# Per-buffer landing semaphores for the alternating row buffers of the first-phase gather windows

A Trainium2 kernel in raw Bass, reviewed for correctness before it was run.

## The reference

~~~python
import numpy as np
import jax
import jax.numpy as jnp
def _softmax(x, axis=-1):
    return jax.nn.softmax(x, axis=axis)
def _gelu(x):
    return jax.nn.gelu(x, approximate=True)
def _silu(x):
    return jax.nn.silu(x)
def _sigmoid(x):
    return jax.nn.sigmoid(x)
def _layernorm(x, axis=-1, eps=1e-05):
    m = jnp.mean(x, axis=axis, keepdims=True)
    v = jnp.var(x, axis=axis, keepdims=True)
    return (x - m) / jnp.sqrt(v + eps)
def _scatter_add(tgt, idx, src, axis=0):
    return tgt.at[idx].add(src)
def _segment_sum(src, seg, n):
    return jax.ops.segment_sum(src, seg, n)
kernel_name = 'mk_gnn_resnorm_d1_gnn_r16_9d0d69'
def setup_inputs(seed: int=0):
    np.random.seed(seed)
    _w = jnp.asarray
    def _rec_inputs():
        import jax
        import jax.numpy as jnp
        _gk = jax.random.key(seed)
        x = -0.0003713 + 1 * jax.random.normal(jax.random.fold_in(_gk, 1), (6250, 256), jnp.float32)
        src = jax.random.randint(jax.random.fold_in(_gk, 2), (100000,), 0, 6250, jnp.int32)
        dst = jax.random.randint(jax.random.fold_in(_gk, 3), (100000,), 0, 6250, jnp.int32)
        _o = jnp.argsort(dst, stable=True)
        src = src[_o]
        dst = dst[_o]
        return (x, src, dst)
    x, src, dst = _rec_inputs()
    def _L0_gnn_setup():
        import jax, jax.numpy as jnp
        import numpy as np
        N_NODES = 3125
        def _gcn_layer(h_in, W, b, src, dst, norm_edge, n_nodes):
            h = h_in @ W
            msg = h[src] * norm_edge[:, None]
            agg = jax.ops.segment_sum(msg, dst, num_segments=n_nodes)
            return agg + b
        key = jax.random.key(seed)
        ks = jax.random.split(key, 8)
        n, c_in, c_out = (N_NODES, 256, 256)
        hid = 2 * c_out
        E = 50000
        x = jax.random.normal(ks[0], (n, c_in), dtype=jnp.float32)
        edge_index = jax.random.randint(ks[1], (2, E), 0, n, dtype=jnp.int64)
        def glorot(k, fan_in, fan_out):
            s = jnp.sqrt(6.0 / (fan_in + fan_out)).astype(jnp.float32)
            return jax.random.uniform(k, (fan_in, fan_out), jnp.float32, -s, s)
        return {'x': x, 'edge_index': edge_index, 'W1': glorot(ks[2], c_in, hid), 'b1': jnp.zeros((hid,), jnp.float32), 'W2': glorot(ks[3], hid, hid), 'b2': jnp.zeros((hid,), jnp.float32), 'W3': glorot(ks[4], hid, c_out), 'b3': jnp.zeros((c_out,), jnp.float32)}
    _L0_gnn_all = _L0_gnn_setup()
    _L0_gnn_in = {k: v for k, v in _L0_gnn_all.items() if k in ('W1', 'b1', 'W2', 'b2', 'W3', 'b3')}
    del _L0_gnn_all
    return {'x': x, 'src': src, 'dst': dst, 'L0_gnn_W1': _L0_gnn_in['W1'], 'L0_gnn_b1': _L0_gnn_in['b1'], 'L0_gnn_W2': _L0_gnn_in['W2'], 'L0_gnn_b2': _L0_gnn_in['b2'], 'L0_gnn_W3': _L0_gnn_in['W3'], 'L0_gnn_b3': _L0_gnn_in['b3']}
def reference(x, src, dst, L0_gnn_W1, L0_gnn_b1, L0_gnn_W2, L0_gnn_b2, L0_gnn_W3, L0_gnn_b3):
    import jax
    import jax.numpy as jnp
    def _L0_gnn_ref(x, edge_index, W1, b1, W2, b2, W3, b3):
        import jax, jax.numpy as jnp
        import numpy as np
        N_NODES = 3125
        def _gcn_layer(h_in, W, b, src, dst, norm_edge, n_nodes):
            h = h_in @ W
            msg = h[src] * norm_edge[:, None]
            agg = jax.ops.segment_sum(msg, dst, num_segments=n_nodes)
            return agg + b
        n = x.shape[0]
        loops = jnp.arange(n, dtype=edge_index.dtype)
        src = jnp.concatenate([edge_index[0], loops])
        dst = jnp.concatenate([edge_index[1], loops])
        deg = jax.ops.segment_sum(jnp.ones_like(dst, dtype=x.dtype), dst, num_segments=n)
        dinv = jnp.where(deg > 0, jax.lax.rsqrt(deg), 0.0)
        norm_edge = dinv[src] * dinv[dst]
        h = x
        for W, b in ((W1, b1), (W2, b2), (W3, b3)):
            h = jax.nn.relu(_gcn_layer(h, W, b, src, dst, norm_edge, n))
        return h
    edge_index = jnp.stack([src, dst])
    x = _layernorm(x + _L0_gnn_ref(x, edge_index, L0_gnn_W1, L0_gnn_b1, L0_gnn_W2, L0_gnn_b2, L0_gnn_W3, L0_gnn_b3), axis=-1)
    return x
_drawn_inputs = setup_inputs
def setup_inputs(seed=0):
    import zlib
    import numpy as np
    out = dict(_drawn_inputs(seed))
    spreads = {'L0_gnn_b1': (0.0, 0.267), 'L0_gnn_b2': (0.0, 0.1), 'L0_gnn_b3': (0.0, 0.1)}
    factors = {'L0_gnn_W1': 8.0}
    for name, (base, spread) in spreads.items():
        noise = np.random.default_rng([zlib.crc32(name.encode()), seed]).standard_normal(out[name].shape)
        drawn = base * np.exp(spread * noise) if base else spread * noise
        out[name] = jnp.asarray(drawn.astype(out[name].dtype))
    for name, factor in factors.items():
        out[name] = (out[name] * factor).astype(out[name].dtype)
    return out
~~~

## The kernel before

This version failed with a semaphore race:

~~~text
SemaphoreRace: Pool (I-2262) increments semaphore 156:landed1 from 64 to 80 and is not ordered after PE (I-11649)'s wait for it >= 64, which can be met by Pool (I-2152) (incremented it to 48), Pool (I-2155) (incremented it to 64) and also by Pool (I-2155) (incremented it to 64) and this update: on hardware the wait may pass after either.
~~~

Parts that the change does not touch are left out, as marked.

~~~python
from contextlib import ExitStack
import concourse.bass as bass
from concourse import mybir
from concourse.alu_op_type import AluOpType as ALU
F32 = mybir.dt.float32
BF16 = mybir.dt.bfloat16
F32R = mybir.dt.float32r
I32 = mybir.dt.int32
ACT = mybir.ActivationFunctionType
AX = mybir.AxisListType
P = 128
SLOTS = 18
FRONT = 9
GROUPS = [range(0, 1), range(1, 3), range(3, 6), range(6, 9), range(9, 12), range(12, 15), range(15, 18)]
SURE = 16
STAY = 12
USED = 4
ORDER = [*range(0, SURE - 1), *range(SURE, SLOTS), SURE - 1]
HOT_DVE = 32
HOT_ACT = 4
HALF = 64
SIDE = 4
HOT = HOT_DVE + HOT_ACT
LAST_PLACES = [(1, 2, 4), (3, 5, 5), (5, 9, 12)]
BIG = 1 << 20
DENSE_1 = 10
DENSE = 28
QUAD = 4
PARTS = 3
NONE = 255
PAIRS = 8
PIECES = [(0, 13), (13, 25), (25, 37), (37, 49)]
LN_EPS = 1e-5
def gnn_program(nc, x, src, dst, W1, b1, W2, b2, W3, b3, out):
    N, C = x.shape
    E = src.shape[0]
    HID = W1.shape[1]
    T = -(-N // P)
    LAST = N - (T - 1) * P
    CH = -(-E // P)
    RA = -(-CH // P)
    COLS = RA * P
    WHOLE = E // P
    REST = E - WHOLE * P
    SWEEP = -(-CH // SLOTS)
    HALVES = 2 * T
    LATE = (T - 1) * P
    KC, KH = C // P, HID // P
    WIDTH = [C, HID, C]
    HSTEPS = -(-CH // (2 * HOT))
    XG = 7
    XSTEPS = T // XG
    GATHER = T - DENSE
    CHUNKS = DENSE * P // (P * QUAD)
    SPAN = P * QUAD // HALF
    PER_HALF = HALF // QUAD
    QUADS = T * QUAD
    GATHER_1 = T - DENSE_1
    PER = 3
    MACRO = GATHER_1 - PER * DENSE_1
    WINDOWS = [0, GATHER_1, GATHER_1 + T]
    SHIFTS = [64, 32, 16, 8, 4, 2, 1]
    X_BY = [(0, 1), (0, 2), (1, 1), (0, 3), (1, 2), (0, 4), (1, 3)]
# ... lines 64 to 70 left out
    GROUP, DENSE_OF = 3, 4
# ... lines 72 to 74 left out
    ROUND, STARTS = 14, (0, 3, 5, 7, 10, 12)
    ROUNDS = (DENSE - DENSE_1) // len(STARTS)
    assert ROUNDS * len(STARTS) == DENSE - DENSE_1 and ROUNDS * ROUND < T - 6 and len(STARTS) % 2 == 0 and ROUND % 2 == 0
    ctx = ExitStack()
    with ctx:
        def sb(name, shape, dt=F32):
            return ctx.enter_context(nc.sbuf_tensor(name, shape, dt))
        def sem(name):
            return ctx.enter_context(nc.semaphore(name))
        table = [nc.dram_tensor(f"table{i}", (T * P, w), F32).ap() for i, w in enumerate(WIDTH)]
        table_parts = [nc.dram_tensor("table0_parts", (T * P, PARTS * C), BF16).ap()]
        places = nc.dram_tensor("places", (P, P), I32).ap()
        keys = nc.dram_tensor("keys", (COLS + 1, 2 * P), I32).ap()
        built = nc.dram_tensor("built", (DENSE * P, T * P), BF16).ap()
# ... lines 89 to 109 left out
        with nc.sbuf_tensor("rows_r", [P, SLOTS * HID], F32R) as rows_r:
            pass
        rows_flat = sb("rows", [P, SLOTS * HID])
        RING = PIECES[0][1]
        ring = [rows_r[:, SLOTS * C + b * RING * P:SLOTS * C + (b + 1) * RING * P].rearrange("p (h d) -> p h d", d=P) for b in range(2)]
        assert SLOTS * C + 2 * RING * P <= SLOTS * HID and all(hi_h - lo_h <= RING for lo_h, hi_h in PIECES)
        rows = rows_flat[:, :].rearrange("p (k w) -> p k w", w=HID)
        rows_of = [rows, rows, rows_flat[:, 0:SLOTS * C].rearrange("p (k w) -> p k w", w=C)]
        post = sb("post", [P, 2 * HID])
        src_f = post[:, 0:COLS]
# ... lines 120 to 125 left out
        with nc.sbuf_tensor("pairs_r", [P, 2, T, C], F32R) as pairs_r:
# ... lines 127 to 135 left out
        HOT_WORDS = (HALF + HALVES) * HOT_DVE // 2
        works = made_tiles[:, :].bitcast(F32)
        work = [works[:, i * HOT_WORDS:(i + 1) * HOT_WORDS] for i in range(2)]
        ASIDE = 5
# ... lines 140 to 213 left out
        eps = sb("eps", [P, 1])
        idx = sb("idx", [P, 2, SLOTS], I32)
        acc = sb("acc", [P, HID])
        agg, aggT = post[:, 0:HID], post[:, HID:2 * HID]
# ... lines 218 to 227 left out
        ps_acc = ctx.enter_context(nc.psum_tensor("ps_acc", [P, HID], F32))
        ps_T = ctx.enter_context(nc.psum_tensor("ps_T", [P, HID], F32))
        ps_h = ctx.enter_context(nc.psum_tensor("ps_h", [P, 512], F32))
        ps_o = ctx.enter_context(nc.psum_tensor("ps_o", [P, HID], F32))
        ps_e = [ctx.enter_context(nc.psum_tensor(f"ps_e{i}", [P, 512], F32)) for i in range(2)]
        ps_d = ctx.enter_context(nc.psum_tensor("ps_d", [P, 512], F32))
        ps_l = ctx.enter_context(nc.psum_tensor("ps_l", [P, 512], F32))
# ... lines 235 to 277 left out
        control_done = sem("control_done")
        dinv_done = sem("dinv_done")
        wide_in = sem("wide_in")
        place_done = sem("place_done")
        place_out = sem("place_out")
        here_done = sem("here_done")
        src_dinv_spread = sem("src_dinv_spread")
        src_dinv_done = sem("src_dinv_done")
        front_scaled = sem("front_scaled")
        back_scaled = sem("back_scaled")
        late_made = sem("late_made")
        late_summed = sem("late_summed")
        x_scaled = [sem("x_scaled_v"), sem("x_scaled_a")]
        table0_out = sem("table0_out")
        pool_step = sem("pool_step")
        act_step = sem("act_step")
        dve_step = sem("dve_step")
        idx_ready = sem("idx_ready")
        front_ready = sem("front_ready")
        back_ready = sem("back_ready")
        landed = [sem(f"landed{g}") for g in range(len(GROUPS))]
        opened = sem("opened")
        slots_used = sem("slots_used")
        window_done = sem("window_done")
        sum_taken = sem("sum_taken")
        own_in = sem("own_in")
        res_in = sem("res_in")
        acc_used = sem("acc_used")
        agg_ready = sem("agg_ready")
        turned = sem("turned")
        aggT_ready = sem("aggT_ready")
        h_done = sem("h_done")
        hT_ready = sem("hT_ready")
        o_done = sem("o_done")
        made_ready = sem("made_ready")
        made_free = sem("made_free")
        stored = sem("stored")
        y_step = sem("y_step")
        var_ready = sem("var_ready")
        sd_ready = sem("sd_ready")
        y_ready = sem("y_ready")
        y3_free = sem("y3_free")
        y_stored = sem("y_stored")
# ... lines 321 to 351 left out
        X_UNITS = [(47 - 2 * i, 2, False) for i in range(22)] + [(3, 2, True), (1, 2, True), (0, 1, True)]
        X_DONE = [0, 0, 0, 3, 7, 13, 19, len(X_UNITS)]
        assert T == 49 and ASIDE == 5 and len(X_DONE) <= MACRO
        FIRST_OF = P - SLOTS
        assert WHOLE >= FIRST_OF and FIRST_OF >= SLOTS
        block = ctx.enter_context(nc.Block())
        def nth(phase, t):
            return phase * T + t
        def nth_of_windows(phase, t):
            return WINDOWS[phase] + t
        def flow_of_dense(k):
            return MACRO + PER + (PER + 1) * k
        def flow_in(m, b):
            return flow_of_dense(m - 1) + (b if b > 0 else -1)
        def tile_of_dense(k):
            return GATHER_1 - 1 + k
        def flow_of_last():
            return T - 2
        def half_in(o):
            for u, start in enumerate(STARTS):
                if o - start in (0, 1):
                    return u, o - start
        def complete_in(o):
            return STARTS.index(o - 2) if o - 2 in STARTS else None
        PAIRS_OF = [(0, 12), (12, 24), (24, 32), (32, 40), (40, 46), (46, T)]
        def place_of(q, layer_1):
            if layer_1:
                return q + DENSE - DENSE_1 - 1
            return DENSE - 1 if isinstance(q, int) and q == DENSE_1 else q - DENSE_1 - 1
        def nth_window(phase, t, per, w):
            return (phase * T + t) * per + w
        def of_gather(g, b):
            return (GROUP + DENSE_OF) * g + 2 * b + 1
        def of_dense(g, d):
            return (GROUP + DENSE_OF) * g + 2 * d
        @block.sync
        def _(sp):
# ... lines 389 to 433 left out
            for g in range(XSTEPS):
                by, nth_of = X_BY[g]
                sp.wait_ge(x_scaled[by], nth_of)
                sp.dma_start(table[0][g * XG * P:(g + 1) * XG * P, :].rearrange("(t p) c -> p t c", p=P),
                             xs[:, g * XG:(g + 1) * XG, :]).then_inc(table0_out, 16)
            def phases(per):
                for phase in range(3):
                    width = WIDTH[phase]
                    if phase == 0:
                        sp.wait_ge(table0_out, 16 * XSTEPS)
# ... lines 444 to 452 left out
                    def store(t, s):
                        sp.wait_ge(made_ready, s + 1)
                        its = made[:, 0:WIDTH[phase + 1]]
                        if phase == 1 and per == 1:
                            its = whole[:, bass.ds(t, 1), :].rearrange("p a c -> p (a c)")
# ... lines 458 to 496 left out
                    def macro(m, of):
                        for b in range(PER):
                            t = MACRO + PER * m + b
                            pieces = (m, place_of(m, True), of, 2 * b) if b < 2 else ()
                            if b == 1 and not (isinstance(m, int) and m == 0):
                                own_rows(t)
                                store_built(*pieces)
                                store(tile_of_dense(m - 1), flow_of_dense(m - 1))
                                store(t - 1, flow_in(m, b))
                                store_built(*pieces[0:3], pieces[3] + 1)
                            elif isinstance(m, int) and m == DENSE_1 - 1 and b == PER - 1:
                                rows_and_store(T - 1, flow_in(m, b), n=t)
                            else:
                                rows_and_store(t, t - 1 if isinstance(m, int) and m == 0 else flow_in(m, b), *pieces)
                    own_rows(0)
                    if phase < 2 and per > 1:
# ... lines 513 to 515 left out
                    elif phase == 0:
                        rows_and_store(1, 0)
                        for t in range(2, len(X_DONE)):
                            rows_and_store(t, t - 1)
                            for u in range(X_DONE[t - 1], X_DONE[t]):
                                store_x_parts(u)
                        with sp.Fori(len(X_DONE), MACRO) as t:
                            rows_and_store(t, t - 1)
                        macro(0, 0)
# ... lines 525 to 599 left out
        def _(pool):
# ... lines 601 to 606 left out
            for k in range(SLOTS):
                g = next(i for i, s in enumerate(GROUPS) if k in s)
                pool.indirect_dma_start(
                    out=rows[:, k, 0:C], out_offset=None, in_=x[:, :],
                    in_offset=bass.IndirectOffsetOnAxis(ap=srcT[:, k:k + 1], axis=0)).then_inc(landed[g], 16)
            pool.wait_ge(wide_in, 16)
            pool.wait_ge(ident_done, 1)
            nc.gpsimd.tensor_scalar(is_here[:, 0, :, :], src_wide[:, 0, :, :], row_f[:, 0:1], None, ALU.is_equal).then_inc(here_done, 1)
            pool.wait_ge(first_kept, 1)
            first_at = pool.value_load(first_base[0:1, 0:1], min_val=0, max_val=FIRST_OF)
            nc.gpsimd.tensor_copy(idx_ahead[:, :], srcT[:, bass.ds(first_at, SLOTS)]).then_inc(ahead_set, 1)
            pool.wait_ge(ahead_set, 1)
            for k in range(1, SLOTS):
                pool.indirect_dma_start(
                    out=rows_by[1][:, k, :], out_offset=None, in_=x[:, :],
                    in_offset=bass.IndirectOffsetOnAxis(ap=idx_ahead[:, k:k + 1], axis=0)).then_inc(ahead_in, 16)
            pool.wait_ge(wide_ahead_in, 16)
            nc.gpsimd.tensor_scalar(is_here[:, 1, :, :], src_wide[:, 1, :, :], row_f[:, 0:1], None, ALU.is_equal).then_inc(here_done, 1)
            def gather(phase, k, of, nodes=T * P, in_parts=False, by=0):
                to, its = rows_of[phase][:, k, 0:WIDTH[phase]], table[phase]
                if by:
                    to = rows_by[1][:, k, :]
                if in_parts:
                    to, its = rows_parts[:, k, :], table_parts[phase]
                g = next(i for i, s in enumerate(GROUPS) if k in s)
                pool.indirect_dma_start(
                    out=to, out_offset=None, in_=its[0:nodes, :],
                    in_offset=bass.IndirectOffsetOnAxis(ap=idx[:, of, k:k + 1], axis=0)).then_inc(landed[g], 16)
            def gather_if(need, phase, k, of, at_least, in_parts, by=0):
                g = next(i for i, s in enumerate(GROUPS) if k in s)
                with pool.If(need >= at_least):
                    gather(phase, k, of, in_parts=in_parts, by=by)
                with pool.Else():
                    pool.inc_swdge_sem([landed[g]], [16])
            def window(phase, v, of, need, nodes=T * P, in_parts=False, afresh=False, by=None):
                back = 1 if by is None else 2
                pool.wait_ge(idx_ready, v)
                pool.wait_ge(opened, v + 1 - back)
                pool.sem_inc(pool_step, 1)
                if need is None or afresh:
                    gather(phase, 0, of, nodes, in_parts, by or 0)
                else:
                    gather_if(need, phase, 0, of, SLOTS, in_parts, by or 0)
                for g in range(1, USED + 1):
                    pool.wait_ge(slots_used, (v - back) * USED + g)
                    pool.sem_inc(pool_step, 1)
                    for k in GROUPS[g]:
                        gather(phase, k, of, nodes, in_parts, by or 0)
                pool.wait_ge(opened, v + 2 - back)
                pool.sem_inc(pool_step, 1)
                for k in range(STAY, SLOTS):
                    if need is None or k < SURE:
                        gather(phase, k, of, nodes, in_parts, by or 0)
                    else:
                        gather_if(need, phase, k, of, k, in_parts, by or 0)
            pool.wait_ge(keys_out, 16 * 2)
            pool.wait_ge(key_rows_done, 1)
            for c in range(CHUNKS):
                pool.indirect_dma_start(
                    out=kw[:, c, :], out_offset=None, in_=keys[:, :],
                    in_offset=bass.IndirectOffsetOnAxis(ap=key_rows[:, c:c + 1], axis=0)).then_inc(kw_in, 16)
            def one_window():
                for phase in range(3):
# ... lines 670 to 678 left out
                    def two(i, alternate=False, us=range(2)):
                        for u in us:
                            t = 2 * i + u + 1
                            need = pool.value_load(need_i[0:1, bass.ds(t, 1)], min_val=0, max_val=99)
                            window(phase, nth_of_windows(phase, t), (WINDOWS[phase] + u + 1) % 2, need,
                                   in_parts=phase == 0 and first_parts, by=(u + 1) % 2 if alternate else None)
                    if phase == 0:
                        first_parts = False
                        two(0, True, range(1, 2))
                        with pool.Fori(1, MACRO // 2) as i:
                            two(i, True)
                        first_parts = True
                        pool.wait_ge(x_parts_stored, 16 * len(X_UNITS))
                        pool.sem_inc(pool_step, 1)
                        need = pool.value_load(need_i[0:1, MACRO:MACRO + 1], min_val=0, max_val=99)
                        window(0, MACRO, 1, need, in_parts=True, afresh=True)
                        need = pool.value_load(need_i[0:1, MACRO + 1:MACRO + 2], min_val=0, max_val=99)
                        window(0, MACRO + 1, 0, need, in_parts=True)
                        with pool.Fori(MACRO // 2 + 1, GATHER_1 // 2 - 1) as i:
                            two(i)
                        t = GATHER_1 - 2
                        need = pool.value_load(need_i[0:1, t:t + 1], min_val=0, max_val=99)
                        window(0, t, t % 2, need, in_parts=True)
                        need = pool.value_load(need_i[0:1, T - 1:T], min_val=0, max_val=99)
                        window(0, GATHER_1 - 1, (GATHER_1 - 1) % 2, need, in_parts=True, afresh=True)
                    else:
                        with pool.Fori(0, (GATHER_1, T, GATHER)[phase] // 2) as i:
# ... lines 706 to 728 left out
        def _(v_):
# ... lines 730 to 765 left out
            with v_.Fori(0, HSTEPS) as i:
                for b in range(2):
                    v_.wait_ge(hot_used, 2 * i + b + 1)
                    c0 = (2 * i + b) * HOT
                    def aside(of, wide):
                        return of[:, bass.ds(c0, HOT_DVE)].rearrange("p (k c) -> p k c", c=SIDE).unsqueeze(2).broadcast_to(
                            [P, HOT_DVE // SIDE, wide, SIDE])
                    v.tensor_tensor(hot_v[b][:, :, 0:HALF, :],
# ... lines 774 to 814 left out
            def indices(base, of):
                v.tensor_copy(idx[:, of, :], srcT[:, bass.ds(base, SLOTS)]).then_inc(idx_ready, 1)
            def prepare(n, t, base, part, to=sel):
                if not isinstance(n, int) or n > 0:
                    if part == 0:
                        v_.wait_ge(slots_used, n * USED - 1)
# ... lines 821 to 843 left out
            for g, group in enumerate(GROUPS):
                if group[0] < FRONT:
                    v_.wait_ge(landed[g], 16 * len(group))
            v.tensor_tensor(rows[:, 0:FRONT, 0:C], rows[:, 0:FRONT, 0:C],
                            src_dinv[:, 0:FRONT].unsqueeze(2).broadcast_to([P, FRONT, C]), ALU.mult).then_inc(front_scaled, 1)
# ... lines 849 to 889 left out
            def prepare_early(n, part, to=sel):
# ... lines 891 to 895 left out
                v.tensor_tensor(to[:, k:k + FRONT, :], numbers.unsqueeze(1).broadcast_to([P, FRONT, P]),
                                early_dst[:, k:k + FRONT].unsqueeze(2).broadcast_to([P, FRONT, P]),
                                ALU.is_equal).then_inc((front_ready, back_ready)[part], 1)
            def take_sum(phase, n, tile, first, ps=ps_acc):
                v_.wait_ge(window_done, n + 1)
                if first:
                    v_.wait_ge(own_in, 16 * (tile + 1))
                w = WIDTH[phase]
                v.tensor_tensor(acc[:, 0:w], ps[:, 0:w], acc[:, 0:w], ALU.add).then_inc(sum_taken, 1)
            def normalize(acc_, t, used, used_to, res_, res_in_, n, seq, y3_, y3_free_, ready):
                v.scalar_tensor_tensor(y1[:, :], acc_, dinv[:, bass.ds(t, 1)], b3b[:, :], ALU.mult, ALU.add).then_inc(used, 1)
# ... lines 907 to 967 left out
            def one_window():
                def steady(phase, t, odd, hots=None, whole=None, units=None, last=False, in_parts=False, tile=None, next_tile=None, dense=None, given=False, with_late=False):
                    n = nth_of_windows(phase, t)
                    t, next_tile = t if tile is None else tile, t + 1 if next_tile is None else next_tile
# ... lines 972 to 990 left out
                    elif phase < 2:
                        v.tensor_copy(idx[:, 1 - odd, :], early_src[:, :]).then_inc(idx_ready, 1)
                    prepare(n, t, base, 1, sel_parts if in_parts else sel)
                def to_next(phase):
# ... lines 995 to 1125 left out
        def _(act):
# ... lines 1127 to 1162 left out
            for k in range(FRONT, SLOTS):
                for g, group in enumerate(GROUPS):
                    if k == group[0]:
                        act.wait_ge(landed[g], 16 * len(group))
                ins = nc.scalar.activation(rows[:, k, 0:C], rows[:, k, 0:C], ACT.Copy, scale=src_dinv[:, k:k + 1])
            ins.then_inc(back_scaled, 1)
# ... lines 1169 to 1178 left out
            def scale_dense(k, s):
# ... lines 1180 to 1183 left out
                act.sem_inc(dense_1_free, 1)
            def relu_T(ps, bias, m):
                nc.scalar.activation(hT[:, m * P:(m + 1) * P], ps, ACT.Relu,
                                     bias=bias[:, m:m + 1]).then_inc(hT_ready, 1)
# ... lines 1188 to 1237 left out
            def load_blocks(j, into, piece):
                lo_h, hi_h = PIECES[piece]
                act.dma_start(blocks[into][:, lo_h:hi_h, :].rearrange("p h d -> p (h d)"),
                              built[bass.ds(j * P, P), lo_h * P:hi_h * P]).then_inc(blocks_in[into], 16)
            def widen(g, x, more=True):
                d, piece = divmod(x, len(PIECES))
                lo_h, hi_h = PIECES[piece]
# ... lines 1245 to 1256 left out
            def one_window():
# ... lines 1258 to 1270 left out
                def first_macro():
                    for b in range(PER):
                        t = MACRO - 1 + b
                        part = b - (PER - 2)
                        tile(0, t, t, t, 1, (2 + part, 0, 1, part) if part >= 0 else None)
                def macro(m, turn, of, build):
                    for b in range(PER):
                        t = MACRO - 1 + PER * m + b
                        s = flow_in(m, b)
                        part = b - (PER - 2)
# ... lines 1281 to 1383 left out
        def _(pe):
# ... lines 1385 to 1404 left out
            with pe.Fori(0, HSTEPS) as i:
                for b in range(2):
                    n = 2 * i + b + 1
                    def add(place, tile):
                        return mm(ps_d[0:HALF, 0:HALVES], place, tile, start=False, stop=False, skip_group_check=True)
                    pe.wait_ge(hot_made_v, n)
                    for c in range(HOT_DVE):
# ... lines 1412 to 1442 left out
            first_rows(ps_d[:, 0:CHUNKS], end_mask)
            pe.wait_ge(counts_in, 1)
            mm(ps_d[:, 0:T + 3], ones[:, :], counts[:, :], start=True, stop=True).then_inc(counts_done, 1)
            spread_dinv(1, (ps_T, ps_l))
            def add_slot(to, phase, k, first, in_parts, start, stop, by=0):
                if in_parts:
                    row = rows_parts[:, k, :] if first is None else first
                    for i in range(PARTS):
                        ins = mm(to[:, 0:C], sel_parts[:, k, :], row[:, i * C:(i + 1) * C], start=start and i == 0,
                                 stop=stop and i == PARTS - 1)
                    return ins
                w = WIDTH[phase]
                row = rows_by[1][:, k, :] if by else rows_of[phase][:, k, 0:w]
                return mm(to[:, 0:w], sel[:, k, :], row if first is None else first, start=start, stop=stop)
            def slots(phase, n, ks, first, need=None, beside=None, ps=None, in_parts=False, by=0, landings=None):
                landings = n + 1 if landings is None else landings
                to = ps_acc if ps is None else ps
                for k in ks:
                    if beside is not None:
                        beside(k)
                    for g, s in enumerate(GROUPS):
                        if k == next(o for o in ORDER if o in s):
                            pe.wait_ge(landed[g], 16 * len(s) * landings)
                    if k == 0:
                        pe.wait_ge(front_ready, n + 1)
                        pe.wait_ge(sum_taken, n + 1 if ps is None else n)
                    if k == FRONT:
                        pe.wait_ge(back_ready, n + 1)
                    if need is not None and k >= SURE:
                        with pe.If(need >= k):
                            add_slot(to, phase, k, None, in_parts, False, False, by)
                        continue
                    ins = add_slot(to, phase, k, first if k == 0 else None, in_parts, k == 0, k == ORDER[-1], by)
                    if k == 0:
                        ins.then_inc(opened, 1)
                    if k in [s[-1] for s in GROUPS[1:USED + 1]]:
                        ins.then_inc(slots_used, 1)
                    if k == ORDER[-1]:
                        ins.then_inc(window_done, 1)
            def turn(phase, s, of=agg, at=0):
                pe.wait_ge(agg_ready, s + 1)
                for m in range(WIDTH[phase] // P):
                    ins = nc.tensor.transpose(ps_T[:, at + m * P:at + (m + 1) * P], of[:, m * P:(m + 1) * P], ident[:, :])
                ins.then_inc(turned, 1)
# ... lines 1487 to 1493 left out
            def product(phase, s):
                w = WIDTH[phase + 1]
                wt = w2 if phase == 0 else w3
                for m in range(KH):
# ... lines 1498 to 1525 left out
                        if h == lo_h:
                            pe.wait_ge(widened, len(PIECES) * (DENSE_OF * g + d) + piece + 1)
                        counts_of = ring[piece % 2][:, h - lo_h, :]
                        end = h == hi_h - 1
                if first and d == 0 and h in [t0 for t0, _ in PAIRS_OF]:
                    pe.wait_ge(pairs_ready, [t0 for t0, _ in PAIRS_OF].index(h) + 1)
                mm(ps_dense[into], counts_of, high_r[:, h, :], start=(h == 0), stop=False)
                ins = mm(ps_dense[into], counts_of, low_r[:, h, :], start=False, stop=(h == T - 1))
                if end:
                    ins.then_inc(dense_piece, 1)
            def dense_1(k, of, hs):
                for h in hs:
                    if h == 0:
                        pe.wait_ge(self_added, k + 1)
                        pe.wait_ge(x_parts, 1)
                        pe.wait_ge(dense_1_free, k + 1)
                    for i in range(PARTS):
                        ins = mm(ps_dense_1, making[of][:, h, :], parts[:, h, i, :], start=(h == 0 and i == 0),
                                 stop=(h == T - 1 and i == PARTS - 1))
                    if h == T - 1:
                        ins.then_inc(dense_1_done, 1)
            def one_window():
                def steady(phase, t, places, beside=None, s=None, ps=None, in_parts=False, afresh=False, tile=None):
                    n = nth_of_windows(phase, t)
                    if s is None:
                        s = nth(phase, t - 1)
                    need = pe.value_load(need_i[0:1, bass.ds(t if tile is None else tile, 1)], min_val=0, max_val=99)
                    if afresh:
                        first = rows_parts[:, 0, :]
                    else:
                        at = pe.value_load(slot0_i[0:1, bass.ds(t, 1)], min_val=0, max_val=SLOTS - 1)
                        its = rows_parts if in_parts else rows_of[phase][:, :, 0:WIDTH[phase]]
                        if phase == 0 and isinstance(t, int) and t < MACRO:
                            its = rows_by[1 - t % 2]
                        first = its[:, bass.ds(at, 1), :].rearrange("p a w -> p (a w)")
                    at_turn, at_hidden, at_product = places
                    by = t % 2 if phase == 0 and isinstance(t, int) and t < MACRO else 0
                    more = (in_parts, by, n)
                    slots(phase, n, ORDER[0:at_turn], first, None, beside, ps, *more)
                    if phase < 2:
                        turn(phase, s)
                    slots(phase, n, ORDER[at_turn:at_hidden], None, need, beside, ps, *more)
                    if phase == 0:
                        hidden(s)
                    slots(phase, n, ORDER[at_hidden:at_product], None, need, beside, ps, *more)
                    if phase < 2:
                        product(phase, s)
                    slots(phase, n, ORDER[at_product:], None, need, beside, ps, *more)
                def building(i, start=1):
                    def beside(k):
                        at = ORDER.index(k)
                        if start <= at < start + PAIRS:
                            build(i, at - start)
                    return beside
                def with_dense(g, b, first=False):
                    def beside(k):
                        u = SLOTS * b + ORDER.index(k)
                        n = SLOTS * GROUP
                        for at in range(u * DENSE_OF * T // n, (u + 1) * DENSE_OF * T // n):
                            d, h = divmod(at, T)
                            dense(g, d, h, first)
                    return beside
                def first_window(phase, beside=None):
                    n = nth_of_windows(phase, 0)
                    ps = ps_sums[n % 2]
                    slots(phase, n, ORDER[:-1], rows_of[phase][:, 0, 0:WIDTH[phase]], None, beside, ps, landings=n)
                    if phase == 1:
                        pe.wait_ge(made_ready, nth(phase, 0))
                    else:
                        pe.wait_ge(late_ready, 1)
                    mm(ps[:, 0:WIDTH[phase]], late[:, :], made[:, 0:WIDTH[phase]], start=False, stop=False)
                    slots(phase, n, ORDER[-1:], None, None, beside, ps, landings=n)
                PLACES = [(5, 9, 12), (5, 9, SLOTS)]
                pe.wait_ge(front_scaled, 2)
                pe.wait_ge(back_scaled, 2)
                for t in range(1, 4):
                    steady(0, t, PLACES[0])
                turn_keys()
                for t in range(4, MACRO - 2):
                    steady(0, t, PLACES[0])
                for part in range(2):
                    steady(0, MACRO - 2 + part, PLACES[0], building(part))
                pe.wait_ge(late_made, 1)
                pe.wait_ge(pair_kept, 2 * PAIRS + 2)
                for k in range(SLOTS):
                    ins = mm(ps_l[:, 0:P], late_hot[:, k, :], first_hot[:, k, :], start=(k == 0), stop=(k == SLOTS - 1))
                ins.then_inc(late_summed, 1)
                DENSE_CUTS, LAST_CUTS = [0, 11, 29, T], [0, 18, T, T]
                def macro(m, of, builds=True):
                    first = isinstance(m, int) and m == 0
                    for b in range(PER):
                        lo_h, hi_h = (DENSE_CUTS if builds else LAST_CUTS)[b:b + 2]
                        final = not builds and b == PER - 1
                        start = SLOTS // 2 if b == 0 else 0
                        places = (2, 4, 7) if final else (7, 10, 13) if b == 1 and not first else PLACES[0]
                        s = None if first else flow_in(m, b)
                        def beside(k):
                            at = ORDER.index(k)
                            if not first and b == 0 and at == 11:
                                turn(0, s + 1, agg_1, C)
# ... lines 1626 to 1640 left out
                            if at >= start:
                                n, wide = hi_h - lo_h, SLOTS - start
                                dense_1(m, of, range(lo_h + (at - start) * n // wide, lo_h + (at - start + 1) * n // wide))
                        steady(0, MACRO + PER * m + b, places, beside, s, in_parts=True, afresh=first and b == 0 or final,
                               tile=T - 1 if final else None)
                macro(0, 0)
# ... lines 1647 to 1654 left out
                with pe.Fori(0, ROUNDS) as i:
                    for o in range(ROUND):
                        half = half_in(o)
                        steady(1, ROUND * i + o + 1, PLACES[1],
                               building(2 * (DENSE_1 + len(STARTS) * i + half[0]) + half[1]) if half is not None else None,
                               ps=ps_sums[(WINDOWS[1] + o + 1) % 2])
                left = ROUND * ROUNDS + 1
                with pe.Fori(0, (T - 1 - left) // 2) as i:
                    for u in range(2):
                        steady(1, left + 2 * i + u, PLACES[1], ps=ps_sums[(WINDOWS[1] + left + u) % 2])
                for t in range(left + (T - 1 - left) // 2 * 2, T):
                    steady(1, t, LAST_PLACES[1] if t == T - 1 else PLACES[1], ps=ps_sums[(WINDOWS[1] + t) % 2])
                turn(1, nth(1, T - 1))
                product(1, nth(1, T - 1))
                def window_of(g, b, odd, first=False):
                    steady(2, GROUP * g + b, LAST_PLACES[2], with_dense(g, b, first), ps=ps_sums[odd])
                first_window(2, with_dense(0, 0, True))
                for b in range(1, GROUP):
# ... lines 1673 to 1677 left out
            def sweeps():
                def rest(phase, t, w0):
                    with pe.Fori(w0, SWEEP) as w:
                        slots(phase, nth_window(phase, t, SWEEP, w), ORDER, rows_of[phase][:, 0, 0:WIDTH[phase]])
                    if phase < 2:
                        turn(phase, nth(phase, t))
# ... lines 1684 to 1691 left out
            pe.wait_ge(back_scaled, 1)
            slots(0, 0, ORDER, rows[:, 0, 0:C])
            pe.wait_ge(control_done, 1)
            pe.wait_ge(weights_in, 16 * 6)
# ... lines 1696 to 1700 left out
_INS = ['x', 'src', 'dst', 'L0_gnn_W1', 'L0_gnn_b1', 'L0_gnn_W2', 'L0_gnn_b2', 'L0_gnn_W3', 'L0_gnn_b3']
def kernel(**inputs):
# ... lines 1703 to 1708 left out
    for name in _INS:
        a = _np.ascontiguousarray(inputs[name])
        arrays[f"in_{name}_dram"] = a
        args.append(nc.dram_tensor(f"in_{name}_dram", a.shape, _mybir.dt.from_np(a.dtype), kind="ExternalInput").ap())
    out = nc.dram_tensor("out_0_dram", inputs["x"].shape, _mybir.dt.float32, kind="ExternalOutput").ap()
    gnn_program(nc, *args, out)
    r = _run(nc, [arrays], core_ids=[0])
    return r.results[0]["out_0_dram"]
~~~

## The change

In the first phase, windows 2 to 8 gather alternately into two row buffers, so Pool may run two windows ahead of TensorE. The change gives the odd buffer its own set of landing semaphores, `landed_odd`, beside `landed`. Each gather signals the set of the buffer it fills, and TensorE waits on that same set. A helper, `rounds_of`, turns a window number into the buffer and the number of landings that buffer must have had, across all three phases.

~~~diff
--- before.py
+++ after.py
@@ -295,8 +295,10 @@
         idx_ready = sem("idx_ready")
         front_ready = sem("front_ready")
         back_ready = sem("back_ready")
         landed = [sem(f"landed{g}") for g in range(len(GROUPS))]
+        landed_odd = [sem(f"landed_odd{g}") for g in range(len(GROUPS))]
+        landed_by = [landed, landed_odd]
         opened = sem("opened")
         slots_used = sem("slots_used")
         window_done = sem("window_done")
         sum_taken = sem("sum_taken")
@@ -630,15 +632,15 @@
                     to, its = rows_parts[:, k, :], table_parts[phase]
                 g = next(i for i, s in enumerate(GROUPS) if k in s)
                 pool.indirect_dma_start(
                     out=to, out_offset=None, in_=its[0:nodes, :],
-                    in_offset=bass.IndirectOffsetOnAxis(ap=idx[:, of, k:k + 1], axis=0)).then_inc(landed[g], 16)
+                    in_offset=bass.IndirectOffsetOnAxis(ap=idx[:, of, k:k + 1], axis=0)).then_inc(landed_by[by][g], 16)
             def gather_if(need, phase, k, of, at_least, in_parts, by=0):
                 g = next(i for i, s in enumerate(GROUPS) if k in s)
                 with pool.If(need >= at_least):
                     gather(phase, k, of, in_parts=in_parts, by=by)
                 with pool.Else():
-                    pool.inc_swdge_sem([landed[g]], [16])
+                    pool.inc_swdge_sem([landed_by[by][g]], [16])
             def window(phase, v, of, need, nodes=T * P, in_parts=False, afresh=False, by=None):
                 back = 1 if by is None else 2
                 pool.wait_ge(idx_ready, v)
                 pool.wait_ge(opened, v + 1 - back)
@@ -1460,10 +1462,10 @@
                 for k in ks:
                     if beside is not None:
                         beside(k)
                     for g, s in enumerate(GROUPS):
-                        if k == next(o for o in ORDER if o in s):
-                            pe.wait_ge(landed[g], 16 * len(s) * landings)
+                        if k == next(o for o in ORDER if o in s) and not (isinstance(landings, int) and landings == 0):
+                            pe.wait_ge(landed_by[by][g], 16 * len(s) * landings)
                     if k == 0:
                         pe.wait_ge(front_ready, n + 1)
                         pe.wait_ge(sum_taken, n + 1 if ps is None else n)
                     if k == FRONT:
@@ -1543,8 +1545,12 @@
                         ins = mm(ps_dense_1, making[of][:, h, :], parts[:, h, i, :], start=(h == 0 and i == 0),
                                  stop=(h == T - 1 and i == PARTS - 1))
                     if h == T - 1:
                         ins.then_inc(dense_1_done, 1)
+            def rounds_of(n):
+                if isinstance(n, int) and n < MACRO:
+                    return n % 2, n // 2 + 1 - n % 2
+                return 0, n - (MACRO - 1) // 2 + 1
             def one_window():
                 def steady(phase, t, places, beside=None, s=None, ps=None, in_parts=False, afresh=False, tile=None):
                     n = nth_of_windows(phase, t)
                     if s is None:
@@ -1558,10 +1564,10 @@
                         if phase == 0 and isinstance(t, int) and t < MACRO:
                             its = rows_by[1 - t % 2]
                         first = its[:, bass.ds(at, 1), :].rearrange("p a w -> p (a w)")
                     at_turn, at_hidden, at_product = places
-                    by = t % 2 if phase == 0 and isinstance(t, int) and t < MACRO else 0
-                    more = (in_parts, by, n)
+                    by, landings = rounds_of(n)
+                    more = (in_parts, by, landings)
                     slots(phase, n, ORDER[0:at_turn], first, None, beside, ps, *more)
                     if phase < 2:
                         turn(phase, s)
                     slots(phase, n, ORDER[at_turn:at_hidden], None, need, beside, ps, *more)
@@ -1587,15 +1593,15 @@
                     return beside
                 def first_window(phase, beside=None):
                     n = nth_of_windows(phase, 0)
                     ps = ps_sums[n % 2]
-                    slots(phase, n, ORDER[:-1], rows_of[phase][:, 0, 0:WIDTH[phase]], None, beside, ps, landings=n)
+                    slots(phase, n, ORDER[:-1], rows_of[phase][:, 0, 0:WIDTH[phase]], None, beside, ps, landings=rounds_of(n)[1])
                     if phase == 1:
                         pe.wait_ge(made_ready, nth(phase, 0))
                     else:
                         pe.wait_ge(late_ready, 1)
                     mm(ps[:, 0:WIDTH[phase]], late[:, :], made[:, 0:WIDTH[phase]], start=False, stop=False)
-                    slots(phase, n, ORDER[-1:], None, None, beside, ps, landings=n)
+                    slots(phase, n, ORDER[-1:], None, None, beside, ps, landings=rounds_of(n)[1])
                 PLACES = [(5, 9, 12), (5, 9, SLOTS)]
                 pe.wait_ge(front_scaled, 2)
                 pe.wait_ge(back_scaled, 2)
                 for t in range(1, 4):
~~~

## The check

The check is the build for the chip, then a run in the instruction-level simulator with its race detector on. The run must end, and the outputs must be finite and agree with the reference within bounds. The ways it can end:

A. it passes
B. a data race: two accesses to the same memory (SBUF, PSUM or DRAM) that nothing orders, a PSUM bank conflict among them
C. a semaphore race: a wait that different increments can meet, or an increment or clear that is not ordered with a wait and can change what the wait sees
D. deadlock or hang: instructions wait on each other for ever, whether the build finds the cycle, the simulator stops, or the run times out
E. NaN or inf turns up in an output or on the way
F. wrong values: finite, but they differ from the reference by more than the check allows
G. a read of memory that was never written or still holds another tile's data, or an access out of bounds
H. the build refuses the kernel: no space, an operand or instruction that the hardware rules do not allow, or a check of the builder such as low-precision accumulation
I. the chip stops the program with an error

## The review, before the run

**Sizes.** N = 6250 gives T = 49, so GATHER_1 = 39, MACRO = 9 and WINDOWS = [0, 39, 88].

**The reported race.** Window 3 was gated with `back = 2`, on `slots_used` of window 1. It could therefore raise `landed1` past 64 while PE's wait for window 2 was not ordered before it. Odd windows now raise another semaphore.

**Counts on `landed`.**
- The prologue gives 1 round. Windows 2, 4, 6 and 8 bring it to 2, 3, 4 and 5. Window 9 (`by=None`) makes 6, and after that n makes n − 3.
- `rounds_of` gives 2//2+1 = 2 and 8//2+1 = 5. For n = 9 it gives 9 − 4 + 1 = 6. All agree.
- Phase 1 opens at n = 39 and waits for 36, with 35 rounds before it plus its own. Phase 2 opens at n = 88 and waits for 85, with 35 + 49 + 1.

**Counts on `landed_odd`.**
- Windows 3, 5 and 7 make 1, 2 and 3. `n // 2 + 1 - n % 2` gives 1, 2 and 3.
- Window 1 was gathered through `ahead_in`, so it gets 0 and the wait is skipped. PE has already passed `front_scaled >= 2` and `back_scaled >= 2`, which should carry that data's arrival.

**Both arms of `gather_if`** signal `landed_by[by][g]`, so a skipped slot still counts. `by` is a Python integer even inside `pool.Fori(1, MACRO // 2)`. There u = 0 is odd t with by = 1, matching PE's n % 2.

**Is the next increment ordered after the wait?** Take window 4 against window 2's waits.
- Groups 1–4: `slots_used >= (v - back) * USED + g` is 8 + g. Window 2's own matmul of group g raises it to that, after its landing wait.
- Group 0: `opened >= 3` is window 2's first matmul.
- Groups 5 and 6: `opened >= 4` is window 3's first matmul, so all of window 2 is over.
- Window 5 against window 3 has the same shape on `landed_odd`.
- Window 9 returns to `back = 1`, with `slots_used >= 32 + g` and `opened` at 9 and 10. That orders it after window 8.

**Row buffers.** The same gates protect the bytes. Slots 12–17 of the older buffer, where the carried slot should lie (`STAY = 12`), are overwritten only after the next window's first matmul has read `rows_by[1 - t % 2]`. Window 9 reads no carried slot (`afresh`).

**Symbolic windows.** PE's windows 1–8 are Python integers. Later ones may be expressions and take `0, n - (MACRO-1)//2 + 1`. Subtraction on expressions is already used in `v - back`. `first_window` passes the new count and leaves `by` at 0. The sweeps keep `landings = n + 1` on `landed`, which is right because they never alternate.

**Group 6.** ORDER visits 16 before 15. The wait sits at 16 and asks for all three landings, so slot 15 is covered.

**Deadlock.** Window v's last part needs window v−1's first matmul. That matmul's own waits are for a landing issued earlier, plus DVE work. No cycle is visible.

**Semaphore space.** Seven more. `landed1` has number 156, and roughly 60 declarations seem to follow, so the total should stay below 256.

**Waits on DVE and ACT** ask for the prologue's single round on `landed`, which is unchanged.

**Numerics** are untouched. The same slots multiply the same rows.

**Least trust.** The two-entry `idx` buffer on DVE. `idx[:, 1 - odd, :]` is rewritten for window n+1 while window n−1's gathers may have read it. This is safe if the write follows `take_sum` of window n−1, because `window_done` then follows every landing wait. Those lines are left out, and the failed run stopped around window 3, before window 4's rewrite was likely reached. A slot 0 gathered afresh in windows 2–8 (need of at least SLOTS) would also be looked for in the other buffer, but that should be rare with these edges.

Chances: A 64%, B 11%, C 8%, D 3%, E 1%, F 7%, G 2%, H 3%, I 1%.

Forecast: A.

## The result

The version passed the check. It also gave the right result on a Trainium2 chip.

## Why

**The race that stopped the version before.** Group 1 has two slots, so one round adds 32 to its semaphore. The prologue brought `landed1` to 32 and window 2 to 64, the value PE waited for. Window 3 was gated with `back = 2`, so its group 1 needed `slots_used >= (3 - 2) * 4 + 1 = 5`, which is window 1's group 1. Nothing placed it after PE's wait of window 2, and its first increment is the reported 64 to 80. An increment of window 3 could therefore stand in for one of window 2.

The gather now ends in `.then_inc(landed_by[by][g], 16)`, and window 3 raises `landed_odd1` from 0. The same update no longer touches the semaphore PE is waiting on.

**The next increment on the same semaphore.** Window 4 is the next to raise `landed`.
- Group g waits for `slots_used >= 8 + g`. Windows 0 and 1 give 8, so window 2's own group g supplies the rest, and that matmul follows PE's landing wait.
- Slot 0 waits for `opened >= 3`, which is window 2's first matmul.
- Groups 5 and 6 wait for `opened >= 4`, which is window 3's first matmul, after all of window 2.

Two windows back is now also one round back on each semaphore. The return to `back = 1` at window 9 asks for `slots_used >= 32 + g`, which is window 8's group g.

**The counts.** `rounds_of` must match what each set really receives.
- `landed` gets one prologue round, then windows 2, 4, 6 and 8, then every window from 9. The waits are 2, 3, 4, 5, then n − 3.
- At n = 38 there are 35 rounds. Phase 1 opens at n = 39 asking for 36, and phase 2 at n = 88 asking for 85.
- `landed_odd` gets windows 3, 5 and 7, and the waits are 1, 2 and 3.
- Window 1 signals `ahead_in` instead. Its count is 0 and the wait is skipped. PE has already waited for `front_scaled >= 2` and `back_scaled >= 2`.

**The skipped slots.** The `Else` arm raises `landed_by[by][g]` too, so a window counts the same whether slots 0, 16 and 17 are gathered or not.

**Slips that would have broken it (none of these was run).**
- Without `- n % 2`, window 1 would ask for one round, and its wait would not be skipped. In PE's order the wait on `landed_odd0` for 16 stands before the matmul that raises `opened` to 2. Pool's window 2 stands at `opened >= 2` before its gathers of slots 12 to 17, and window 3 is the first to raise `landed_odd0`. PE would wait for window 3's landing and Pool for window 1's matmul: a hang.
- Keeping n for n >= MACRO would ask for 9 rounds at window 9, where only 6 can come.
- One round too few there would let PE read rows still in flight.
- Leaving the `Else` arm on `landed[g]` would starve `landed_odd0` when an odd window skips slot 0, or `landed_odd6` when it skips slot 16 or 17, and would add to `landed0` or `landed6` without an order.

**Not settled.** The order of DVE's rewriting of `idx` against Pool's reads rests here on the clean run, not on a line worked out.

## On a chip

The simulator plays one timing of the gathers, while the Trainium skill's page on DMA bandwidth and descriptors says that a DMA's engines finish independently and that two DMAs in flight on one semaphore can meet a wait before the earlier has landed. The race detector reported no such wait here, and the run on the chip gave the right result. Other inputs stay open; that rests on the code.

## The review in hindsight

The forecast was right. The deciding step was under "Is the next increment ordered after the wait?", where window 4 was set against window 2's waits group by group with real thresholds: 8 + g, 3 and 4. Together with the round counts for both semaphore sets, including the offsets at n = 9, 39 and 88, this closed both the reported race and the likeliest new hang.

Two steps were thinner. "No cycle is visible" was argued briefly and without thresholds, though the numbers bear it out: in windows 2 to 8, window v's last part needs `opened >= v`, which is window v − 1's first matmul, and every gather that matmul needs was issued earlier in Pool's order. And the slot 0 branch was dismissed as "should be rare" without a count; about 16 slots of edges per tile against SLOTS = 18 would have given that some ground. Neither changed the outcome.

## What to carry to other kernels

When a producer is allowed to run one more window ahead, check its semaphores as well as its buffers: an increment of the later window must not be able to meet the wait of the earlier one. The Trainium skill's DMA page advises one semaphore per slot in flight; with that done, still check that the next increment on each semaphore cannot meet the wait before it in place of one that the wait counts. After the split, recount every wait on each semaphore, including the rounds it no longer receives, the trip that signals elsewhere, both arms of a conditional, and the place where the alternation ends.
